# A change to a kernel

A Trainium2 kernel in Tile for eight cores. Each change is traced through the code before it is run; then its result is given, and at the end why.

## The inputs

From the reference program:

~~~python
kernel_name = 'mk_cond_seq_d2_seqx_r4_fa4fac'
~~~

The reference program's inputs, by name, type and shape, before any split over the cores:

~~~text
x: bfloat16 [8, 512, 256]
cond_256: bfloat16 [8, 64]
L0_cond_attn_gamma_w: bfloat16 [256, 64]
L0_cond_attn_beta_w: bfloat16 [256, 64]
L0_cond_W_q: bfloat16 [256, 256]
L0_cond_W_k: bfloat16 [256, 256]
L0_cond_W_v: bfloat16 [256, 256]
L0_cond_W_o: bfloat16 [256, 256]
L0_cond_attn_alpha_w: bfloat16 [256, 64]
L0_cond_ffn_gamma_w: bfloat16 [256, 64]
L0_cond_ffn_beta_w: bfloat16 [256, 64]
L0_cond_gate_w: bfloat16 [1024, 256]
L0_cond_hidden_w: bfloat16 [1024, 256]
L0_cond_out_w: bfloat16 [256, 1024]
L0_cond_out_b: bfloat16 [256]
L0_cond_ffn_alpha_w: bfloat16 [256, 64]
L1_cond_weight: bfloat16 [256]
L1_cond_bias: bfloat16 [256]
L1_cond_lin_w: bfloat16 [256, 64]
L1_cond_lin_b: bfloat16 [256]
~~~

## The kernel

This version passes the check below.

~~~python
from concourse import mybir
import concourse.bass as bass
F32 = mybir.dt.float32
BF = mybir.dt.bfloat16
ACT = mybir.ActivationFunctionType
ALU = mybir.AluOpType
AX = mybir.AxisListType
P = "L0_cond_"
L = "L1_cond_"
def input_shard_spec():
    c = ("core_a", "core_b", "hbm")
    return {"x": (c, None, None), "cond_256": (c, None)}
def kernel(tc, ins, outs):
    nc = tc.nc
    out = outs[0]
    T, D, HID = 512, 256, 1024
    SHIFT = 50.0
    cm = []
    def pool(name, bufs, space=None):
        p = tc.tile_pool(name=name, bufs=bufs) if space is None else tc.tile_pool(name=name, bufs=bufs, space=space)
        cm.append(p)
        return p.__enter__()
    const = pool("const", 1)
    work = pool("work", 2)
    pwork = pool("pwork", 4)
    PS = bass.MemoryType.PSUM
    ps_s = pool("ps_s", 2, PS)
    ps_a = pool("ps_a", 2, PS)
    ps_m = pool("ps_m", 2, PS)
    every = const.tile([128, 4, 8, D], BF, name="every")
    coll = tc.collective(replica_groups=[list(range(8))], shared_outs=[every[:]], sems=4)
    cc = coll.__enter__()
    x_sb = const.tile([128, 4, D], BF, name="x_sb")
    xr = ins["x"][0, :, :].rearrange("(t p) d -> p t d", p=128)
    wq_n = const.tile([128, 2, D], BF, name="wq_n")
    wk_n = const.tile([128, 2, D], BF, name="wk_n")
    wv_n = const.tile([128, 2, D], BF, name="wv_n")
    wo_n = const.tile([128, 2, D], BF, name="wo_n")
    gb_n = const.tile([128, 2, 2, 64], BF, name="gb_n")
    cw_n = const.tile([128, 5, 2, 64], BF, name="cw_n")
    t_bc = const.tile([128, 64], BF, name="t_bc")
    vec = const.tile([128, 4, 2], BF, name="vec")
    g_n = const.tile([128, 8, D], BF, name="g_n")
    h_n = const.tile([128, 8, D], BF, name="h_n")
    o_n = const.tile([128, 2, HID], BF, name="o_n")
    def wload(eng, dst, n):
        eng.dma_start(out=dst, in_=ins[n].rearrange("(c p) d -> p c d", p=128))
    nc.sync.dma_start(out=x_sb[:, 0:2, :], in_=xr[:, 0:2, :])
    nc.sync.dma_start(out=x_sb[:, 2:4, :], in_=xr[:, 2:4, :])
    wload(nc.sync, wk_n[:], P + "W_k")
    wload(nc.sync, wq_n[:], P + "W_q")
    nc.scalar.dma_start(out=t_bc[:], in_=ins["cond_256"][0:1, :].broadcast_to([128, 64]))
    wload(nc.scalar, gb_n[:, 0], P + "attn_gamma_w")
    wload(nc.scalar, gb_n[:, 1], P + "attn_beta_w")
    wload(nc.sync, wv_n[:], P + "W_v")
    for i, n in enumerate((P + "attn_alpha_w", P + "ffn_gamma_w", P + "ffn_beta_w", P + "ffn_alpha_w", L + "lin_w")):
        wload(nc.gpsimd, cw_n[:, i], n)
    wload(nc.sync, wo_n[:], P + "W_o")
    wload(nc.sync, g_n[:], P + "gate_w")
    wload(nc.sync, h_n[:], P + "hidden_w")
    wload(nc.sync, o_n[:], P + "out_w")
    for i, n in enumerate((L + "weight", L + "bias", L + "lin_b", P + "out_b")):
        nc.gpsimd.dma_start(out=vec[:, i, :], in_=ins[n].rearrange("(c p) -> p c", p=128))
    identf = const.tile([128, 128], F32, name="identf")
    ident = const.tile([128, 128], BF, name="ident")
    nc.vector.memset(identf[:], 1.0)
    nc.gpsimd.affine_select(out=identf[:], in_=identf[:], pattern=[[-1, 128]], compare_op=ALU.is_equal, fill=0.0, base=0, channel_multiplier=1)
    nc.vector.tensor_copy(ident[:], identf[:])
    ind = const.tile([128, 1], F32, name="ind")
    nc.vector.tensor_reduce(ind[:], identf[:].rearrange("p (a b) -> p a b", b=32)[:, :, 16:18], axis=AX.XY, op=ALU.add)
    neghalf = const.tile([128, 8], F32, name="neghalf")
    nc.vector.memset(neghalf[:], -0.5)
    wqT = const.tile([128, 2, 16, 32], BF, name="wqT")
    wkT = const.tile([128, 2, 16, 32], BF, name="wkT")
    wvT = const.tile([128, 2, D], BF, name="wvT")
    nc.vector.memset(wqT[:], 0.0)
    nc.vector.memset(wkT[:], 0.0)
    Vp = const.tile([128, 4, 16, 17], BF, name="Vp")
    nc.vector.memset(Vp[:, :, :, 16], 1.0)
    mpad = [const.tile([128, 4, 4, 32], BF, name="mpad%d" % i) for i in range(2)]
    for m in mpad:
        nc.gpsimd.memset(m[:], 0.0)
        nc.gpsimd.memset(m[:, :, :, 17], -SHIFT)
    cprod = const.tile([128, 14, 64], F32, name="cprod")
    cv = const.tile([128, 14], F32, name="cv")
    def cond(src, lo, n):
        nc.vector.tensor_tensor(cprod[:, lo : lo + n], src.rearrange("p a b k -> p (a b) k"), t_bc[:].unsqueeze(1).broadcast_to([128, n, 64]), op=ALU.mult)
        nc.vector.tensor_reduce(cv[:, lo : lo + n], cprod[:, lo : lo + n], axis=AX.X, op=ALU.add)
    def col(i, c):
        return cv[:, 2 * i + c : 2 * i + c + 1]
    GAM, BET, ALP, FGAM, FBET, FALP, LIN = range(7)
    cond(gb_n[:], 0, 4)
    sq = const.tile([128, 4, D], BF, name="sq")
    ss = const.tile([128, 4], F32, name="ss")
    epsc = const.tile([128, 1], F32, name="epsc")
    nc.vector.memset(epsc[:], 1e-6)
    for t in range(4):
        nc.scalar.activation(sq[:, t, :], x_sb[:, t, :], ACT.Square, accum_out=ss[:, t : t + 1])
    ms = const.tile([128, 4], F32, name="ms")
    rs = const.tile([128, 4], F32, name="rs")
    nc.scalar.activation(ms[:], ss[:], ACT.Sqrt, scale=1.0 / D, bias=epsc[:, 0:1])
    nc.vector.reciprocal(rs[:], ms[:])
    xn = const.tile([128, 4, D], BF, name="xn")
    hT = const.tile([128, 2, T], BF, name="hT")
    def w_trans(w_n, wT, kind):
        pt = ps_m.tile([128, 2, D], BF, name="m")
        for ic in range(2):
            for oc in range(2):
                nc.tensor.transpose(pt[:, ic, oc * 128 : (oc + 1) * 128], w_n[:, oc, ic * 128 : (ic + 1) * 128], ident[:])
        if kind == 2:
            nc.vector.tensor_copy(wT[:], pt[:])
        else:
            for ic in range(2):
                nc.vector.tensor_scalar(wT[:, ic, :, 0:16], pt[:, ic, :].rearrange("p (h e) -> p h e", e=16), 0.25 if kind == 0 else 1.0, None, op0=ALU.mult)
    w_trans(wk_n, wkT, 1)
    w_trans(wq_n, wqT, 0)
    qT1 = const.tile([128, 4, T], BF, name="qT1")
    qT2 = const.tile([128, 4, T], BF, name="qT2")
    kT = const.tile([128, 4, T], BF, name="kT")
    def make_h(t0, n):
        for t in range(t0, t0 + n):
            nc.vector.tensor_scalar(xn[:, t, :], x_sb[:, t, :], rs[:, t : t + 1], None, op0=ALU.mult)
        pt = ps_m.tile([128, 2, n * 128], BF, name="m")
        for c in range(2):
            for t in range(n):
                nc.tensor.transpose(pt[:, c, t * 128 : (t + 1) * 128], xn[:, t0 + t, c * 128 : (c + 1) * 128], ident[:])
        sl = slice(t0 * 128, (t0 + n) * 128)
        nc.vector.tensor_scalar(hT[:, 0, sl], pt[:, 0, :], col(GAM, 0), col(BET, 0), op0=ALU.mult, op1=ALU.add)
        nc.scalar.activation(hT[:, 1, sl], pt[:, 1, :], ACT.Identity, scale=col(GAM, 1), bias=col(BET, 1))
    def qk_tile(wT, dst, t, eng):
        pq = ps_m.tile([128, 4, 128], F32, name="m")
        for g in range(4):
            for c in range(2):
                nc.tensor.matmul(pq[:, g, :], lhsT=wT[:, c, 4 * g : 4 * g + 4, :].rearrange("p a b -> p (a b)"), rhs=hT[:, c, t * 128 : (t + 1) * 128], start=(c == 0), stop=(c == 1))
        d = dst[:, :, t * 128 : (t + 1) * 128]
        if dst is kT:
            if eng == "act":
                nc.scalar.activation(d, pq[:], ACT.Identity, bias=ind[:, 0:1])
            else:
                nc.vector.tensor_scalar(d, pq[:], ind[:, 0:1], None, op0=ALU.add)
        elif eng == "act":
            nc.scalar.copy(d, pq[:])
        else:
            nc.vector.tensor_copy(d, pq[:])
    def v_tile(t):
        pv = ps_m.tile([128, D], F32, name="m")
        for c in range(2):
            nc.tensor.matmul(pv[:], lhsT=hT[:, c, t * 128 : (t + 1) * 128], rhs=wvT[:, c, :], start=(c == 0), stop=(c == 1))
        nc.vector.tensor_copy(Vp[:, t, :, 0:16], pv[:].rearrange("p (h e) -> p h e", e=16))
    def row_shift(qt):
        mp = mpad[qt % 2]
        for hp in range(2):
            pm = ps_s.tile([128, 2, 4, 128], F32, name="s")
            for g in range(4):
                for jj in range(2):
                    r = 32 * (2 * hp + jj)
                    nc.tensor.matmul(pm[:, jj, g, :], lhsT=qT1[r : r + 32, g, qt * 128 : (qt + 1) * 128], rhs=kT[r : r + 32, g, 0:128], start=True, stop=True)
            nc.vector.tensor_reduce(mp[:, :, 2 * hp : 2 * hp + 2, 16].rearrange("p g j -> p j g"), pm[:], axis=AX.X, op=ALU.max, negate=True)
        pt = ps_m.tile([128, 4, 128], BF, name="m")
        for g in range(4):
            nc.tensor.transpose(pt[:, g, :], mp[:, g].rearrange("p a b -> p (a b)"), ident[:])
        nc.vector.tensor_tensor(qT2[:, :, qt * 128 : (qt + 1) * 128], pt[:], qT1[:, :, qt * 128 : (qt + 1) * 128], op=ALU.add)
    accs = {}
    def attend(qt, g, hp):
        if (g, hp) == (0, 0):
            accs[qt] = ps_a.tile([128, 16, 32], F32, name="a")
        acc = accs[qt]
        ps = ps_s.tile([128, 2, 4, 128], F32, name="s")
        for kc in range(4):
            for jj in range(2):
                r = 32 * (2 * hp + jj)
                nc.tensor.matmul(ps[:, jj, kc, :], lhsT=kT[r : r + 32, g, kc * 128 : (kc + 1) * 128], rhs=qT2[r : r + 32, g, qt * 128 : (qt + 1) * 128], start=True, stop=True)
        pt = pwork.tile([128, 2, 4, 128], BF, name="pt")
        nc.scalar.activation(pt[:], ps[:], ACT.Exp)
        for jj in range(2):
            h = 4 * g + 2 * hp + jj
            for kc in range(4):
                nc.tensor.matmul(acc[:, h, 0:17], lhsT=pt[:, jj, kc, :], rhs=Vp[:, kc, h, :], start=(kc == 0), stop=(kc == 3))
    woT = const.tile([128, 2, D], BF, name="woT")
    gT = const.tile([128, 2, HID], BF, name="gT")
    hwT = const.tile([128, 2, HID], BF, name="hwT")
    oT = const.tile([128, 8, D], BF, name="oT")
    W2 = const.tile([128, D], F32, name="W2")
    C2 = const.tile([128, D], F32, name="C2")
    FOB = const.tile([128, D], F32, name="FOB")
    cols = const.tile([128, 3, 2], F32, name="cols")
    def early_cols():
        cond(cw_n[:], 4, 10)
        vf = const.tile([128, 4, 2], F32, name="vf")
        tb = const.tile([128, 2], F32, name="tb")
        nc.vector.tensor_copy(vf[:], vec[:])
        nc.vector.tensor_tensor(tb[:], cv[:, 2 * LIN : 2 * LIN + 2], vf[:, 2, :], op=ALU.add)
        nc.scalar.activation(tb[:], tb[:], ACT.Tanh)
        nc.vector.tensor_tensor(cols[:, 0, :], vf[:, 0, :], vf[:, 0, :], op=ALU.mult)
        nc.vector.tensor_tensor(tb[:], tb[:], vf[:, 1, :], op=ALU.add)
        nc.vector.tensor_tensor(tb[:], tb[:], vf[:, 0, :], op=ALU.mult)
        nc.vector.tensor_tensor(cols[:, 1, :], tb[:], vf[:, 1, :], op=ALU.add)
        nc.vector.tensor_tensor(cols[:, 2, :], cv[:, 2 * FALP : 2 * FALP + 2], vf[:, 3, :], op=ALU.mult)
        for c in range(2):
            nc.gpsimd.tensor_scalar(wo_n[:, c, :], wo_n[:, c, :], col(ALP, c), 1.0, op0=ALU.mult, op1=ALU.mult)
        for c in range(2):
            nc.gpsimd.tensor_scalar(o_n[:, c, :], o_n[:, c, :], col(FALP, c), 0.5, op0=ALU.mult, op1=ALU.mult)
    def late_weights():
        pt = ps_m.tile([128, 2, D], BF, name="m")
        for v in range(2):
            for c in range(2):
                nc.tensor.transpose(pt[:, v, c * 128 : (c + 1) * 128], wo_n[:, c, v * 128 : (v + 1) * 128], ident[:])
        nc.vector.tensor_copy(woT[:], pt[:])
        for src, dst in ((g_n, gT), (h_n, hwT)):
            for c in range(2):
                pt = ps_m.tile([128, HID], BF, name="m")
                for o in range(8):
                    nc.tensor.transpose(pt[:, o * 128 : (o + 1) * 128], src[:, o, c * 128 : (c + 1) * 128], ident[:])
                nc.vector.tensor_copy(dst[:, c, :], pt[:])
        for o0 in range(0, 8, 4):
            pt = ps_m.tile([128, 4, D], BF, name="m")
            for o in range(4):
                for c in range(2):
                    nc.tensor.transpose(pt[:, o, c * 128 : (c + 1) * 128], o_n[:, c, (o0 + o) * 128 : (o0 + o + 1) * 128], ident[:])
            nc.vector.tensor_copy(oT[:, o0 : o0 + 4, :], pt[:])
        cb = const.tile([128, 3, 2, 128], F32, name="cb")
        nc.vector.tensor_copy(cb[:], cols[:].unsqueeze(3).broadcast_to([128, 3, 2, 128]))
        for i, dst in enumerate((W2, C2, FOB)):
            pb = ps_m.tile([128, D], F32, name="m")
            for c in range(2):
                nc.tensor.matmul(pb[:, c * 128 : (c + 1) * 128], lhsT=cb[:, i, c, :], rhs=identf[:], start=True, stop=True)
            nc.vector.tensor_copy(dst[:], pb[:])
    def tail(qt, last):
        acc = accs[qt]
        rc = work.tile([128, 16], F32, name="rc")
        on = work.tile([128, 16, 16], BF, name="on")
        OT = work.tile([128, 2, 128], BF, name="OT")
        x1 = work.tile([128, D], F32, name="x1")
        x1b = work.tile([128, D], F32, name="x1b")
        s2 = work.tile([128, 1], F32, name="s2")
        r2 = work.tile([128, 1], F32, name="r2")
        junk = work.tile([128, D], BF, name="junk")
        xn2 = work.tile([128, D], BF, name="xn2")
        h2 = work.tile([128, 2, 128], BF, name="h2")
        nc.vector.reciprocal(rc[:], acc[:, :, 16])
        nc.vector.tensor_tensor(on[:], acc[:, :, 0:16], rc[:].unsqueeze(2).broadcast_to([128, 16, 16]), op=ALU.mult)
        pt = ps_m.tile([128, 2, 128], BF, name="m")
        onf = on[:].rearrange("p a b -> p (a b)")
        for c in range(2):
            nc.tensor.transpose(pt[:, c, :], onf[:, c * 128 : (c + 1) * 128], ident[:])
        nc.vector.tensor_copy(OT[:], pt[:])
        po = ps_m.tile([128, D], F32, name="m")
        for c in range(2):
            nc.tensor.matmul(po[:], lhsT=OT[:, c, :], rhs=woT[:, c, :], start=(c == 0), stop=(c == 1))
        nc.vector.tensor_tensor(x1[:], po[:], x_sb[:, qt, :], op=ALU.add)
        nc.scalar.activation(junk[:], x1[:], ACT.Square, accum_out=s2[:])
        nc.vector.tensor_scalar(s2[:], s2[:], 1.0 / D, 1e-6, op0=ALU.mult, op1=ALU.add)
        nc.gpsimd.tensor_tensor(r2[:], s2[:], neghalf[:, 0:1], op=ALU.pow)
        nc.vector.tensor_scalar(xn2[:], x1[:], r2[:, 0:1], None, op0=ALU.mult)
        nc.gpsimd.tensor_tensor(x1b[:], x1[:], FOB[:], op=ALU.add)
        pt = ps_m.tile([128, 2, 128], BF, name="m")
        for c in range(2):
            nc.tensor.transpose(pt[:, c, :], xn2[:, c * 128 : (c + 1) * 128], ident[:])
            nc.vector.tensor_scalar(h2[:, c, :], pt[:, c, :], col(FGAM, c), col(FBET, c), op0=ALU.mult, op1=ALU.add)
        yT = work.tile([128, 8, 128], BF, name="yT")
        for o in range(0, 8, 2):
            pg = ps_m.tile([128, 2, 2, 128], F32, name="m")
            for i, w in enumerate((gT, hwT)):
                for oo in range(2):
                    for c in range(2):
                        nc.tensor.matmul(pg[:, i, oo, :], lhsT=w[:, c, (o + oo) * 128 : (o + oo + 1) * 128], rhs=h2[:, c, :], start=(c == 0), stop=(c == 1))
            th = work.tile([128, 2, 128], F32, name="th")
            if last:
                nc.scalar.activation(th[:], pg[:, 0], ACT.Silu)
                nc.vector.scalar_tensor_tensor(yT[:, o : o + 2, :], th[:], 2.0, pg[:, 1], op0=ALU.mult, op1=ALU.mult)
            else:
                a1 = work.tile([128, 2, 128], F32, name="a1")
                nc.scalar.activation(th[:], pg[:, 0], ACT.Tanh, scale=0.5)
                nc.vector.scalar_tensor_tensor(a1[:], th[:], 1.0, pg[:, 0], op0=ALU.add, op1=ALU.mult)
                nc.vector.tensor_tensor(yT[:, o : o + 2, :], a1[:], pg[:, 1], op=ALU.mult)
        pf = ps_m.tile([128, D], F32, name="m")
        for o in range(8):
            nc.tensor.matmul(pf[:], lhsT=yT[:, o, :], rhs=oT[:, o, :], start=(o == 0), stop=(o == 7))
        x2 = work.tile([128, D], F32, name="x2")
        nc.vector.tensor_tensor(x2[:], pf[:], x1b[:], op=ALU.add)
        st = work.tile([128, 6], F32, name="st")
        mv = work.tile([128, 2], F32, name="mv")
        ve = work.tile([128, 1], F32, name="ve")
        rr = work.tile([128, 1], F32, name="rr")
        z = work.tile([128, D], F32, name="z")
        nc.vector.bn_stats(st[:], x2[:])
        nc.vector.bn_aggr(mv[:], st[:])
        nc.vector.tensor_scalar(ve[:], mv[:, 1:2], 1e-5, None, op0=ALU.add)
        nc.gpsimd.tensor_tensor(rr[:], ve[:], neghalf[:, 0:1], op=ALU.pow)
        nc.vector.scalar_tensor_tensor(z[:], x2[:], mv[:, 0:1], W2[:], op0=ALU.subtract, op1=ALU.mult)
        res = work.tile([128, D], BF, name="res%d" % qt)
        nc.vector.scalar_tensor_tensor(res[:], z[:], rr[:, 0:1], C2[:], op0=ALU.mult, op1=ALU.add)
        inc = cc.remote_dma_broadcast_einops(every[:, qt], res[:], remote_sem=cc.sems[qt], repeat="R p f -> S p R f")
        cc.wait_inc(cc.sems[qt], inc, acquire=[every[:, qt]])
        nc.sync.dma_start(out=out[:, qt * 128 : (qt + 1) * 128, :].rearrange("r p d -> p r d"), in_=every[:, qt])
    make_h(0, 1)
    qk_tile(wkT, kT, 0, "dve")
    qk_tile(wqT, qT1, 0, "act")
    row_shift(0)
    make_h(1, 3)
    w_trans(wv_n, wvT, 2)
    for t in range(1, 4):
        qk_tile(wkT, kT, t, "act" if t != 2 else "dve")
    for t in range(4):
        v_tile(t)
    early_cols()
    for t in range(1, 4):
        qk_tile(wqT, qT1, t, "dve")
    units = [(g, hp) for g in range(4) for hp in range(2)]
    for qt in range(4):
        for i, (g, hp) in enumerate(units):
            attend(qt, g, hp)
            if i == 3 and qt < 3:
                row_shift(qt + 1)
        if qt == 0:
            late_weights()
        tail(qt, qt == 3)
    coll.__exit__(None, None, None)
    for p in reversed(cm):
        p.__exit__(None, None, None)
~~~

## The check

Each version is built for the chip and then run in the instruction-level simulator with its race detector on. The run must end, and the outputs must be finite and agree with the reference within bounds. A version can fail by a data race, a semaphore race, a deadlock, NaN or inf, wrong values, a read of memory that it has not written, or a refusal by the build. The simulator fills memory that was never written with NaN and refuses most reads of bytes that still belong to an earlier tile. Tile gives a tile its slot at its first write; tiles of one tag take their slots in the order in which the code first writes them, while other ready work may be reordered; a deadlock over slots is found when the kernel is built.

## Change 1, to the kernel above

~~~diff
--- before.py
+++ after.py
@@ -46,21 +46,21 @@
     def wload(eng, dst, n):
         eng.dma_start(out=dst, in_=ins[n].rearrange("(c p) d -> p c d", p=128))
     nc.sync.dma_start(out=x_sb[:, 0:2, :], in_=xr[:, 0:2, :])
+    nc.scalar.dma_start(out=t_bc[:], in_=ins["cond_256"][0:1, :].broadcast_to([128, 64]))
     nc.sync.dma_start(out=x_sb[:, 2:4, :], in_=xr[:, 2:4, :])
+    wload(nc.scalar, gb_n[:, 0], P + "attn_gamma_w")
     wload(nc.sync, wk_n[:], P + "W_k")
+    wload(nc.scalar, gb_n[:, 1], P + "attn_beta_w")
     wload(nc.sync, wq_n[:], P + "W_q")
-    nc.scalar.dma_start(out=t_bc[:], in_=ins["cond_256"][0:1, :].broadcast_to([128, 64]))
-    wload(nc.scalar, gb_n[:, 0], P + "attn_gamma_w")
-    wload(nc.scalar, gb_n[:, 1], P + "attn_beta_w")
     wload(nc.sync, wv_n[:], P + "W_v")
+    wload(nc.sync, wo_n[:], P + "W_o")
     for i, n in enumerate((P + "attn_alpha_w", P + "ffn_gamma_w", P + "ffn_beta_w", P + "ffn_alpha_w", L + "lin_w")):
-        wload(nc.gpsimd, cw_n[:, i], n)
-    wload(nc.sync, wo_n[:], P + "W_o")
+        wload(nc.sync, cw_n[:, i], n)
+    for i, n in enumerate((L + "weight", L + "bias", L + "lin_b", P + "out_b")):
+        nc.sync.dma_start(out=vec[:, i, :], in_=ins[n].rearrange("(c p) -> p c", p=128))
     wload(nc.sync, g_n[:], P + "gate_w")
     wload(nc.sync, h_n[:], P + "hidden_w")
     wload(nc.sync, o_n[:], P + "out_w")
-    for i, n in enumerate((L + "weight", L + "bias", L + "lin_b", P + "out_b")):
-        nc.gpsimd.dma_start(out=vec[:, i, :], in_=ins[n].rearrange("(c p) -> p c", p=128))
     identf = const.tile([128, 128], F32, name="identf")
     ident = const.tile([128, 128], BF, name="ident")
     nc.vector.memset(identf[:], 1.0)
@@ -68,19 +68,23 @@
     nc.vector.tensor_copy(ident[:], identf[:])
     ind = const.tile([128, 1], F32, name="ind")
     nc.vector.tensor_reduce(ind[:], identf[:].rearrange("p (a b) -> p a b", b=32)[:, :, 16:18], axis=AX.XY, op=ALU.add)
+    blk = const.tile([128, 4], F32, name="blk")
+    nc.vector.tensor_reduce(blk[:], identf[:].rearrange("p (a b) -> p a b", b=32), axis=AX.X, op=ALU.add)
     neghalf = const.tile([128, 8], F32, name="neghalf")
-    nc.vector.memset(neghalf[:], -0.5)
+    nc.gpsimd.memset(neghalf[:], -0.5)
+    warm = const.tile([128, 1], F32, name="warm")
+    nc.scalar.activation(warm[:], neghalf[:, 0:1], ACT.Exp)
     wqT = const.tile([128, 2, 16, 32], BF, name="wqT")
     wkT = const.tile([128, 2, 16, 32], BF, name="wkT")
     wvT = const.tile([128, 2, D], BF, name="wvT")
+    nc.vector.memset(wkT[:], 0.0)
     nc.vector.memset(wqT[:], 0.0)
-    nc.vector.memset(wkT[:], 0.0)
     Vp = const.tile([128, 4, 16, 17], BF, name="Vp")
-    nc.vector.memset(Vp[:, :, :, 16], 1.0)
+    nc.gpsimd.memset(Vp[:, :, :, 16], 1.0)
     mpad = [const.tile([128, 4, 4, 32], BF, name="mpad%d" % i) for i in range(2)]
     for m in mpad:
-        nc.gpsimd.memset(m[:], 0.0)
-        nc.gpsimd.memset(m[:, :, :, 17], -SHIFT)
+        nc.vector.memset(m[:], 0.0)
+        nc.vector.memset(m[:, :, :, 17], -SHIFT)
     cprod = const.tile([128, 14, 64], F32, name="cprod")
     cv = const.tile([128, 14], F32, name="cv")
     def cond(src, lo, n):
@@ -92,14 +96,13 @@
     cond(gb_n[:], 0, 4)
     sq = const.tile([128, 4, D], BF, name="sq")
     ss = const.tile([128, 4], F32, name="ss")
-    epsc = const.tile([128, 1], F32, name="epsc")
-    nc.vector.memset(epsc[:], 1e-6)
+    ms = const.tile([128, 4], F32, name="ms")
+    rs = const.tile([128, 4], F32, name="rs")
     for t in range(4):
         nc.scalar.activation(sq[:, t, :], x_sb[:, t, :], ACT.Square, accum_out=ss[:, t : t + 1])
-    ms = const.tile([128, 4], F32, name="ms")
-    rs = const.tile([128, 4], F32, name="rs")
-    nc.scalar.activation(ms[:], ss[:], ACT.Sqrt, scale=1.0 / D, bias=epsc[:, 0:1])
-    nc.vector.reciprocal(rs[:], ms[:])
+    for t in (0, 2):
+        nc.vector.tensor_scalar(ms[:, t : t + 2], ss[:, t : t + 2], 1.0 / D, 1e-6, op0=ALU.mult, op1=ALU.add)
+        nc.gpsimd.tensor_tensor(rs[:, t : t + 2], ms[:, t : t + 2], neghalf[:, 0:2], op=ALU.pow)
     xn = const.tile([128, 4, D], BF, name="xn")
     hT = const.tile([128, 2, T], BF, name="hT")
     def w_trans(w_n, wT, kind):
@@ -117,49 +120,49 @@
     qT1 = const.tile([128, 4, T], BF, name="qT1")
     qT2 = const.tile([128, 4, T], BF, name="qT2")
     kT = const.tile([128, 4, T], BF, name="kT")
+    Kb = const.tile([128, 4, 4, 64], BF, name="Kb")
     def make_h(t0, n):
         for t in range(t0, t0 + n):
-            nc.vector.tensor_scalar(xn[:, t, :], x_sb[:, t, :], rs[:, t : t + 1], None, op0=ALU.mult)
+            if t % 2 == 0:
+                nc.vector.tensor_scalar(xn[:, t, :], x_sb[:, t, :], rs[:, t : t + 1], None, op0=ALU.mult)
+            else:
+                nc.scalar.activation(xn[:, t, :], x_sb[:, t, :], ACT.Copy, scale=rs[:, t : t + 1])
         pt = ps_m.tile([128, 2, n * 128], BF, name="m")
-        for c in range(2):
-            for t in range(n):
+        for t in range(n):
+            for c in range(2):
                 nc.tensor.transpose(pt[:, c, t * 128 : (t + 1) * 128], xn[:, t0 + t, c * 128 : (c + 1) * 128], ident[:])
         sl = slice(t0 * 128, (t0 + n) * 128)
         nc.vector.tensor_scalar(hT[:, 0, sl], pt[:, 0, :], col(GAM, 0), col(BET, 0), op0=ALU.mult, op1=ALU.add)
         nc.scalar.activation(hT[:, 1, sl], pt[:, 1, :], ACT.Identity, scale=col(GAM, 1), bias=col(BET, 1))
-    def qk_tile(wT, dst, t, eng):
-        pq = ps_m.tile([128, 4, 128], F32, name="m")
-        for g in range(4):
-            for c in range(2):
-                nc.tensor.matmul(pq[:, g, :], lhsT=wT[:, c, 4 * g : 4 * g + 4, :].rearrange("p a b -> p (a b)"), rhs=hT[:, c, t * 128 : (t + 1) * 128], start=(c == 0), stop=(c == 1))
-        d = dst[:, :, t * 128 : (t + 1) * 128]
-        if dst is kT:
-            if eng == "act":
-                nc.scalar.activation(d, pq[:], ACT.Identity, bias=ind[:, 0:1])
-            else:
-                nc.vector.tensor_scalar(d, pq[:], ind[:, 0:1], None, op0=ALU.add)
-        elif eng == "act":
-            nc.scalar.copy(d, pq[:])
-        else:
-            nc.vector.tensor_copy(d, pq[:])
+    def proj(wT, g):
+        pq = ps_m.tile([128, T], F32, name="m")
+        for c in range(2):
+            nc.tensor.matmul(pq[:], lhsT=wT[:, c, 4 * g : 4 * g + 4, :].rearrange("p a b -> p (a b)"), rhs=hT[:, c, :], start=(c == 0), stop=(c == 1))
+        return pq
+    def qk_group(g):
+        pk = proj(wkT, g)
+        nc.scalar.activation(kT[:, g, :], pk[:], ACT.Identity, bias=ind[:, 0:1])
+        nc.vector.tensor_tensor(Kb[:, g], kT[:, g, 0:64].unsqueeze(1).broadcast_to([128, 4, 64]), blk[:].unsqueeze(2).broadcast_to([128, 4, 64]), op=ALU.mult)
+        pq = proj(wqT, g)
+        nc.vector.tensor_copy(qT1[:, g, :], pq[:])
     def v_tile(t):
         pv = ps_m.tile([128, D], F32, name="m")
         for c in range(2):
             nc.tensor.matmul(pv[:], lhsT=hT[:, c, t * 128 : (t + 1) * 128], rhs=wvT[:, c, :], start=(c == 0), stop=(c == 1))
         nc.vector.tensor_copy(Vp[:, t, :, 0:16], pv[:].rearrange("p (h e) -> p h e", e=16))
-    def row_shift(qt):
+    def row_shift(qt, g0, n):
         mp = mpad[qt % 2]
-        for hp in range(2):
-            pm = ps_s.tile([128, 2, 4, 128], F32, name="s")
-            for g in range(4):
-                for jj in range(2):
-                    r = 32 * (2 * hp + jj)
-                    nc.tensor.matmul(pm[:, jj, g, :], lhsT=qT1[r : r + 32, g, qt * 128 : (qt + 1) * 128], rhs=kT[r : r + 32, g, 0:128], start=True, stop=True)
-            nc.vector.tensor_reduce(mp[:, :, 2 * hp : 2 * hp + 2, 16].rearrange("p g j -> p j g"), pm[:], axis=AX.X, op=ALU.max, negate=True)
-        pt = ps_m.tile([128, 4, 128], BF, name="m")
-        for g in range(4):
-            nc.tensor.transpose(pt[:, g, :], mp[:, g].rearrange("p a b -> p (a b)"), ident[:])
-        nc.vector.tensor_tensor(qT2[:, :, qt * 128 : (qt + 1) * 128], pt[:], qT1[:, :, qt * 128 : (qt + 1) * 128], op=ALU.add)
+        qs = slice(qt * 128, (qt + 1) * 128)
+        for gg in range(g0, g0 + n, 2):
+            k = min(2, n)
+            pm = ps_m.tile([128, k, 4, 64], F32, name="m")
+            for i in range(k):
+                nc.tensor.matmul(pm[:, i].rearrange("p a b -> p (a b)"), lhsT=qT1[:, gg + i, qs], rhs=Kb[:, gg + i].rearrange("p a b -> p (a b)"), start=True, stop=True)
+            nc.vector.tensor_reduce(mp[:, gg : gg + k, :, 16], pm[:], axis=AX.X, op=ALU.max, negate=True)
+        pt = ps_m.tile([128, n, 128], BF, name="m")
+        for i in range(n):
+            nc.tensor.transpose(pt[:, i, :], mp[:, g0 + i].rearrange("p a b -> p (a b)"), ident[:])
+        nc.vector.tensor_tensor(qT2[:, g0 : g0 + n, qs], pt[:], qT1[:, g0 : g0 + n, qs], op=ALU.add)
     accs = {}
     def attend(qt, g, hp):
         if (g, hp) == (0, 0):
@@ -293,28 +296,32 @@
         inc = cc.remote_dma_broadcast_einops(every[:, qt], res[:], remote_sem=cc.sems[qt], repeat="R p f -> S p R f")
         cc.wait_inc(cc.sems[qt], inc, acquire=[every[:, qt]])
         nc.sync.dma_start(out=out[:, qt * 128 : (qt + 1) * 128, :].rearrange("r p d -> p r d"), in_=every[:, qt])
-    make_h(0, 1)
-    qk_tile(wkT, kT, 0, "dve")
-    qk_tile(wqT, qT1, 0, "act")
-    row_shift(0)
-    make_h(1, 3)
-    w_trans(wv_n, wvT, 2)
-    for t in range(1, 4):
-        qk_tile(wkT, kT, t, "act" if t != 2 else "dve")
-    for t in range(4):
-        v_tile(t)
+    make_h(0, 2)
+    make_h(2, 2)
+    qk_group(0)
+    row_shift(0, 0, 1)
+    attend(0, 0, 0)
+    attend(0, 0, 1)
+    for g in range(1, 4):
+        qk_group(g)
+        row_shift(0, g, 1)
+        attend(0, g, 0)
+        attend(0, g, 1)
+        if g == 1:
+            w_trans(wv_n, wvT, 2)
+            for t in range(4):
+                v_tile(t)
+    row_shift(1, 0, 4)
     early_cols()
-    for t in range(1, 4):
-        qk_tile(wqT, qT1, t, "dve")
-    units = [(g, hp) for g in range(4) for hp in range(2)]
-    for qt in range(4):
-        for i, (g, hp) in enumerate(units):
-            attend(qt, g, hp)
+    for qt in range(1, 4):
+        for i in range(8):
+            attend(qt, i // 2, i % 2)
             if i == 3 and qt < 3:
-                row_shift(qt + 1)
-        if qt == 0:
+                row_shift(qt + 1, 0, 4)
+        if qt == 1:
             late_weights()
-        tail(qt, qt == 3)
+        tail(qt - 1, False)
+    tail(3, True)
     coll.__exit__(None, None, None)
     for p in reversed(cm):
         p.__exit__(None, None, None)
~~~

### Trace

1. The diff, hunk by hunk.
 - Loads: `t_bc` and `gb_n` loads move among the sync loads. `cw_n` and `vec` loads move from the gpsimd queue to sync. Tiles and shapes are the same.
 - Constants: new `blk` [128,4] and `warm` [128,1]. Several memsets change engine (`neghalf` and `Vp[:, :, :, 16]` to gpsimd, `mpad` to vector).
 - RMS statistics: `epsc` and the Sqrt go. `ms`/`rs` come in two halves through a gpsimd `ALU.pow`.
 - `make_h`: odd `t` uses ScalarE Copy with a per-partition scale.
 - `qk_tile` becomes `proj`/`qk_group`, with a new `Kb` [128,4,4,64]. `row_shift` takes `g0, n`, and its `pm` moves from tag "s" to tag "m".
 - Main sequence: query tile 0's attention is interleaved with the projections, `w_trans(wv_n...)` and `v_tile` move inside the `g == 1` trip, and the tails of query tiles 0 to 2 are each delayed by one query tile.

2. Loads. Does any consumer lose its writer? `cw_n` is read in `early_cols` through `cond(cw_n[:], 4, 10)`, and the five loads cover indices 0 to 4. `vec` gets indices 0 to 3. Both are written earlier in program order under the same names, and Tile makes the semaphores. Closed.

3. Constants. `identf.rearrange("p (a b) -> p a b", b=32)` is [128,4,32]. Reducing X gives [128,4], with 1.0 where partition p lies in block a. `warm` reads `neghalf[:, 0:1]` after the gpsimd memset of all eight columns, and exp(-0.5) is finite. The `Vp` memset still covers only column 16 of the 17 in the last dimension, for every tile and head. Columns 0:16 have one writer in the file, `v_tile`. That matters in step 8.

4. Statistics. For t=0 the halves are `ss[:, 0:2]`, `ms[:, 0:2]`, `rs[:, 0:2]`, and for t=2 columns 2:4. All four `ss` columns are written by the preceding Square activations. `neghalf[:, 0:2]` is [128,2], matching. The operands are in SBUF, so GpSimd may reach them. The value (mean square + 1e-6)^-0.5 equals the former reciprocal of the square root. Closed.

5. `make_h(0, 2)` and `make_h(2, 2)`. The PSUM tile is 2×256 bf16 = 1024 bytes, one bank. t=0 and 2 go through VectorE, t=1 and 3 through ScalarE with `scale=rs[:, t : t + 1]`, an SBUF per-partition pointer, which the Trainium skill's page "ScalarE: Activation LUTs" lists as an operand form. After both calls `hT` covers columns 0:256 and 256:512, so `proj`, which reads `hT[:, c, :]` whole, finds every byte written.

6. `proj` and `qk_group`. `pq` is 512 fp32 = 2048 bytes, one bank, N=512. `qk_group(0)` writes `kT[:, 0, :]`, then `Kb[:, 0]` from `kT[:, 0, 0:64]` times `blk`, both broadcast to [128,4,64], then `qT1[:, 0, :]`. Both inputs start at partition 0, so the quadrants agree. `Kb[p,g,a,j]` is nonzero only where p is in block a, so one K=128 matmul gives each head's 64 key scores separately. The `ind` rows 16 and 17 of `kT` meet zero rows of `qT1`, since `wqT` was cleared there. The product is right.

7. `row_shift`. For `(0, 0, 1)`: gg=0, k=1, `pm` [128,1,4,64] is 1024 bytes, the matmul N is 256, and the reduction writes `mp[:, 0:1, :, 16]`. For `(1, 0, 4)`: gg=0 and 2, k=2, `pm` is 2048 bytes, one bank, with groups in columns 0:256 and 256:512. Can the second `start=True` harm the first? It clears written bits, not data, and nothing accumulates across the two groups. `mpad` was zeroed whole, with -50 in column 17. `qT2[:, g0 : g0 + n, qs]` is written before `attend` reads it. The maximum over 64 keys instead of 128 is only a shift that cancels in the softmax. PSUM: "s" 2 slots of 2 banks, "a" 2, "m" 2, together 8. It fits.

8. The main sequence by hand. In order: `make_h(0, 2)`, `make_h(2, 2)`, `qk_group(0)`, `row_shift(0, 0, 1)`, `attend(0, 0, 0)`, `attend(0, 0, 1)`. Then g=1: `qk_group(1)`, `row_shift(0, 1, 1)`, `attend(0, 1, 0)`, `attend(0, 1, 1)`, and only after these `w_trans(wv_n, wvT, 2)` and `v_tile(0..3)`. The diff does not alter `attend`'s body. It ends with `nc.tensor.matmul(acc[:, h, 0:17], lhsT=pt[:, jj, kc, :], rhs=Vp[:, kc, h, :], ...)`. Who has written `Vp[:, 0, 0, 0:16]` at the first such matmul (h=0, kc=0)? Only column 16 has been written, by the memset.

9. Could Tile's reordering bring `v_tile` first? Dependencies follow access history in the written order. The matmul reads `Vp` before `nc.vector.tensor_copy(Vp[:, t, :, 0:16], ...)` writes it, so the edge is write-after-read: the copy waits for the matmul. No schedule supplies the values in time. Nor is there a deferred PV part in `attend`: the matmuls stand in the same call. The first four calls cover heads 0 to 7 of query tile 0, and all read unwritten columns. Groups 2 and 3 come after `v_tile` and are sound. In the earlier code all four `v_tile` calls preceded every `attend`.

10. Remaining places. `ps_a` has two slots: acc 0 and acc 1 are live together, `tail(0)` reads acc 0 before acc 2 is first written in `attend(2, 0, 0)`, and so on to `tail(3, True)`. No slot cycle appears. `late_weights()` comes at qt=1 before `tail(0)`, and after `early_cols` has scaled `wo_n` and `o_n`. `cc.sems[qt]` is one per tail, with tails still in order 0 to 3.

11. The fault in steps 8 and 9 is certain on every schedule: the PV matmul for head 0 of tile 0 reads 16 of 17 `Vp` columns that nothing has written. The simulator holds NaN there, so NaN would follow in `acc` and the output, but the unwritten read is the origin and comes first. The forecast is a read of never-written memory, with NaN as the alternative report.

Verdict before the run: it reads memory that it has not written, or goes out of bounds (chance of passing: 3 in 100).

### Result

The version read memory that it had not written, or went out of bounds.

~~~text
concourse.bass_interp.WorkerFailure: Worker process crashed during simulation: 1 (exit code 1), 2 (exit code 1), 3 (exit code 1), 4 (exit code 1), 5 (exit code 1), 6 (exit code 1), 7 (exit code 1), 8 (exit code 1)
Worker 1 raised RuntimeError: Attempt to read data for sbuf tensor Vp_167 (id: 28) accessed memory that's partially uninitialized
(The other workers' errors are in this exception's `raised`, and on stderr.)
~~~

## Trying a fix

Steps 8 and 9 of the trace found this fault. `Vp_167` in the message is the tile `Vp`; it is partially uninitialized because only column 16 is set before `attend(0, 0, 0)` reads `Vp[:, kc, h, :]`. The repair must place `w_trans(wv_n, wvT, 2)` and all four `v_tile` calls before that first read.

~~~diff
--- before.py
+++ after.py
@@ -301,4 +301,7 @@
     qk_group(0)
     row_shift(0, 0, 1)
+    w_trans(wv_n, wvT, 2)
+    for t in range(4):
+        v_tile(t)
     attend(0, 0, 0)
     attend(0, 0, 1)
@@ -308,8 +311,4 @@
         attend(0, g, 0)
         attend(0, g, 1)
-        if g == 1:
-            w_trans(wv_n, wvT, 2)
-            for t in range(4):
-                v_tile(t)
     row_shift(1, 0, 4)
     early_cols()
~~~

Both `make_h` calls precede the moved block, so `hT` is whole, and `wvT` is written before `v_tile` reads it. Every `attend` then finds all 17 columns of `Vp` written. The five moved "m" tiles are each read and released in turn, and no PSUM size changes. The remaining risk is a fault hidden so far: the 64-key shift, the block-masked `Kb` product or the delayed tails. Recounted, these look sound, so a pass is likely. Chance of passing: 90 in 100.

The patched version passed the check.

The pass confirms that the read of unwritten `Vp` columns is gone and that no second fault showed in the simulator; the patched version was not run on a chip. The patch cures the fault. It gives up part of the overlap: the V work now stands ahead of the first four `attend` calls in the written order. Splitting `attend`, so that its scores precede the V work, is another place to mend. No hunk was tested alone.

## Why change 1 failed

The deciding rule comes from the language: Tile takes dependencies from the accesses in the order in which the code writes them, so a producer written after its reader becomes a write that waits for the read. In the original kernel, the four `v_tile` calls ahead of the `qt` loop gave the protection.

A chip would be harmed too (not run): heads 0 to 7 of query tile 0 would multiply whatever SBUF held.

The trace in hindsight. The forecast was right, and by the right cause. Step 8 decided it, by asking who had written `Vp[:, 0, 0, 0:16]` before the first PV matmul, and step 9 closed the escape through reordering. Both hold. The result settles step 11's alternative: the unwritten read was reported, not NaN. The pass of the patched version, which keeps the `Kb` shift, the `pow` statistics and the delayed tails, supports steps 4 to 7 and 10 in the simulator only.

To carry over. When a change moves a producer later to start other work earlier, check every read inside the calls now ahead of it, including the tail of a helper whose body the diff leaves alone. A memset of one column does not cover the rest of the slice read.
